# Edge-attribute scores of the last GNN layer moved out of layer 2's batch loop and computed in large chunks between layers

A Trainium2 kernel in raw Bass, reviewed for correctness before it was run.

## The reference

~~~python
import numpy as np
import jax
import jax.numpy as jnp
def _softmax(x, axis=-1):
    return jax.nn.softmax(x, axis=axis)
def _gelu(x):
    return jax.nn.gelu(x, approximate=True)
def _silu(x):
    return jax.nn.silu(x)
def _sigmoid(x):
    return jax.nn.sigmoid(x)
def _layernorm(x, axis=-1, eps=1e-05):
    m = jnp.mean(x, axis=axis, keepdims=True)
    v = jnp.var(x, axis=axis, keepdims=True)
    return (x - m) / jnp.sqrt(v + eps)
def _scatter_add(tgt, idx, src, axis=0):
    return tgt.at[idx].add(src)
def _segment_sum(src, seg, n):
    return jax.ops.segment_sum(src, seg, n)
kernel_name = 'mk_gnn_resnorm_d4_gnn_r32_6cab62'
def setup_inputs(seed: int=0):
    np.random.seed(seed)
    _w = jnp.asarray
    def _rec_inputs():
        import jax
        import jax.numpy as jnp
        _gk = jax.random.key(seed)
        x = 0.4998 + 0.2887 * jax.random.normal(jax.random.fold_in(_gk, 1), (3125, 16), jnp.float32)
        _s = jax.random.randint(jax.random.fold_in(_gk, 2), (50000,), 0, 3125, jnp.int32)
        _d = jax.random.randint(jax.random.fold_in(_gk, 3), (50000,), 0, 3125, jnp.int32)
        _loop = jnp.arange(3125, dtype=jnp.int32)
        src = jnp.concatenate([_s, _d, _loop])
        dst = jnp.concatenate([_d, _s, _loop])
        _o = jnp.argsort(dst, stable=True)
        src = src[_o]
        dst = dst[_o]
        edge_attr_16 = -0.00010739 + 0.99994 * jax.random.normal(jax.random.fold_in(_gk, 12), (103125, 16), jnp.float32)
        edge_type_8 = jax.random.randint(jax.random.fold_in(_gk, 14), (103125,), 0, 8, jnp.int32)
        edge_type_90 = jax.random.randint(jax.random.fold_in(_gk, 15), (103125,), 0, 90, jnp.int32)
        edge_weight = jax.random.uniform(jax.random.fold_in(_gk, 16), (103125,), jnp.float32, 0.0, 1)
        return (x, src, dst, edge_attr_16, edge_type_8, edge_type_90, edge_weight)
    x, src, dst, edge_attr_16, edge_type_8, edge_type_90, edge_weight = _rec_inputs()
    def _L0_gnn_setup():
        import jax, jax.numpy as jnp
        import numpy as np
        N_NODES = 3125
        key = jax.random.key(seed)
        k1, k2, k3, k4 = jax.random.split(key, 4)
        E = 100000
        D = 16
        x = jax.random.uniform(k1, (N_NODES, D), dtype=jnp.float32)
        edge_index = jax.random.randint(k2, (2, E), 0, N_NODES, dtype=jnp.int64)
        edge_probs = jax.random.uniform(k3, (E,), dtype=jnp.float32)
        weight = jnp.ones((D,), dtype=jnp.float32)
        self_loop_weight = jnp.asarray(0.1, dtype=jnp.float32)
        return {'x': x, 'edge_index': edge_index, 'edge_probs': edge_probs, 'weight': weight, 'self_loop_weight': self_loop_weight}
    _L0_gnn_all = _L0_gnn_setup()
    _L0_gnn_in = {k: v for k, v in _L0_gnn_all.items() if k in ('weight', 'self_loop_weight')}
    del _L0_gnn_all
    def _L1_gnn_setup():
        import jax, jax.numpy as jnp
        import numpy as np
        N_NODES = 15625
        N_EDGES = 156250
        D = 16
        key = jax.random.key(seed)
        k1, k2, k3, k4 = jax.random.split(key, 4)
        x = jax.random.normal(k1, (N_NODES, D), dtype=jnp.float32)
        edge_index = jax.random.randint(k2, (2, N_EDGES), 0, N_NODES, dtype=jnp.int32)
        scale = 1.0 / np.sqrt(D)
        W_l = jax.random.uniform(k3, (D, D), minval=-scale, maxval=scale, dtype=jnp.float32)
        b_l = jnp.zeros((D,), dtype=jnp.float32)
        W_r = jax.random.uniform(k4, (D, D), minval=-scale, maxval=scale, dtype=jnp.float32)
        return {'x': x, 'edge_index': edge_index, 'W_l': W_l, 'b_l': b_l, 'W_r': W_r}
    _L1_gnn_all = _L1_gnn_setup()
    _L1_gnn_in = {k: v for k, v in _L1_gnn_all.items() if k in ('W_l', 'b_l', 'W_r')}
    del _L1_gnn_all
    def _L2_gnn_setup():
        import jax, jax.numpy as jnp
        import numpy as np
        N_NODES = 3125
        N_EDGES = 31250
        MSG_DIM = 16
        HID_DIM = 16
        N_EDGE_TYPE = 8
        key = jax.random.key(seed)
        ks = jax.random.split(key, 9)
        features = jax.random.normal(ks[0], (N_NODES, HID_DIM), dtype=jnp.float32)
        edge_src = jax.random.randint(ks[1], (N_EDGES,), 0, N_NODES, dtype=jnp.int32)
        edge_dst = jax.random.randint(ks[2], (N_EDGES,), 0, N_NODES, dtype=jnp.int32)
        edge_type = jax.random.randint(ks[3], (N_EDGES,), 0, N_EDGE_TYPE, dtype=jnp.int32)
        edge_emb = jax.random.normal(ks[4], (N_EDGE_TYPE, MSG_DIM * HID_DIM), dtype=jnp.float32) * 0.1
        s = 1.0 / np.sqrt(HID_DIM)
        w_ih = jax.random.uniform(ks[5], (3 * HID_DIM, MSG_DIM), minval=-s, maxval=s, dtype=jnp.float32)
        w_hh = jax.random.uniform(ks[6], (3 * HID_DIM, HID_DIM), minval=-s, maxval=s, dtype=jnp.float32)
        b_ih = jax.random.uniform(ks[7], (3 * HID_DIM,), minval=-s, maxval=s, dtype=jnp.float32)
        b_hh = jax.random.uniform(ks[8], (3 * HID_DIM,), minval=-s, maxval=s, dtype=jnp.float32)
        return {'features': features, 'edge_src': edge_src, 'edge_dst': edge_dst, 'edge_type': edge_type, 'edge_emb': edge_emb, 'w_ih': w_ih, 'w_hh': w_hh, 'b_ih': b_ih, 'b_hh': b_hh}
    _L2_gnn_all = _L2_gnn_setup()
    _L2_gnn_in = {k: v for k, v in _L2_gnn_all.items() if k in ('edge_emb', 'w_ih', 'w_hh', 'b_ih', 'b_hh')}
    del _L2_gnn_all
    def _L3_gnn_setup():
        import jax, jax.numpy as jnp
        import numpy as np
        N, E, IN, OUT, R, B = (50000, 25000, 16, 16, 90, 30)
        key = jax.random.key(seed)
        ks = jax.random.split(key, 9)
        h = jax.random.normal(ks[0], (N, IN), dtype=jnp.float32)
        he = jax.random.normal(ks[1], (E, IN), dtype=jnp.float32)
        Ws = jax.random.normal(ks[2], (OUT, IN), dtype=jnp.float32) * 0.1
        Wa = jax.random.normal(ks[3], (1, 3 * OUT), dtype=jnp.float32) * 0.1
        weight = jax.random.normal(ks[4], (B, IN, OUT), dtype=jnp.float32) * 0.1
        w_comp = jax.random.normal(ks[5], (R, B), dtype=jnp.float32) * 0.1
        src = jax.random.randint(ks[6], (E,), 0, N)
        dst = jax.random.randint(ks[7], (E,), 0, N)
        rel_type = jax.random.randint(ks[8], (E,), 0, R)
        return {'h': h, 'he': he, 'Ws': Ws, 'Wa': Wa, 'weight': weight, 'w_comp': w_comp, 'src': src, 'dst': dst, 'rel_type': rel_type}
    _L3_gnn_all = _L3_gnn_setup()
    _L3_gnn_in = {k: v for k, v in _L3_gnn_all.items() if k in ('Ws', 'Wa', 'weight', 'w_comp')}
    del _L3_gnn_all
    return {'x': x, 'src': src, 'dst': dst, 'edge_attr_16': edge_attr_16, 'edge_type_8': edge_type_8, 'edge_type_90': edge_type_90, 'edge_weight': edge_weight, 'L0_gnn_weight': _L0_gnn_in['weight'], 'L0_gnn_self_loop_weight': _L0_gnn_in['self_loop_weight'], 'L1_gnn_W_l': _L1_gnn_in['W_l'], 'L1_gnn_b_l': _L1_gnn_in['b_l'], 'L1_gnn_W_r': _L1_gnn_in['W_r'], 'L2_gnn_edge_emb': _L2_gnn_in['edge_emb'], 'L2_gnn_w_ih': _L2_gnn_in['w_ih'], 'L2_gnn_w_hh': _L2_gnn_in['w_hh'], 'L2_gnn_b_ih': _L2_gnn_in['b_ih'], 'L2_gnn_b_hh': _L2_gnn_in['b_hh'], 'L3_gnn_Ws': _L3_gnn_in['Ws'], 'L3_gnn_Wa': _L3_gnn_in['Wa'], 'L3_gnn_weight': _L3_gnn_in['weight'], 'L3_gnn_w_comp': _L3_gnn_in['w_comp']}
def reference(x, src, dst, edge_attr_16, edge_type_8, edge_type_90, edge_weight, L0_gnn_weight, L0_gnn_self_loop_weight, L1_gnn_W_l, L1_gnn_b_l, L1_gnn_W_r, L2_gnn_edge_emb, L2_gnn_w_ih, L2_gnn_w_hh, L2_gnn_b_ih, L2_gnn_b_hh, L3_gnn_Ws, L3_gnn_Wa, L3_gnn_weight, L3_gnn_w_comp):
    import jax
    import jax.numpy as jnp
    def _L0_gnn_ref(x, edge_index, edge_probs, weight, self_loop_weight):
        import jax, jax.numpy as jnp
        import numpy as np
        N_NODES = 3125
        src = edge_index[0]
        dst = edge_index[1]
        messages = x[src] * edge_probs[:, None] * weight
        out = jax.ops.segment_sum(messages, dst, num_segments=N_NODES)
        out = out + x * self_loop_weight
        return jnp.clip(x + out, 0.0, 1.0)
    def _L1_gnn_ref(x, edge_index, W_l, b_l, W_r):
        import jax, jax.numpy as jnp
        import numpy as np
        N_NODES = 15625
        N_EDGES = 156250
        D = 16
        src = edge_index[0]
        dst = edge_index[1]
        n = x.shape[0]
        agg = jax.ops.segment_sum(x[src], dst, num_segments=n)
        cnt = jax.ops.segment_sum(jnp.ones((src.shape[0],), dtype=x.dtype), dst, num_segments=n)
        mean = agg / jnp.maximum(cnt, 1.0)[:, None]
        return mean @ W_l.T + b_l + x @ W_r.T
    def _L2_gnn_ref(features, edge_src, edge_dst, edge_type, edge_emb, w_ih, w_hh, b_ih, b_hh):
        import jax, jax.numpy as jnp
        import numpy as np
        N_NODES = 3125
        N_EDGES = 31250
        MSG_DIM = 16
        HID_DIM = 16
        N_EDGE_TYPE = 8
        n_nodes = features.shape[0]
        A = edge_emb[edge_type].reshape(-1, MSG_DIM, HID_DIM)
        h_src = features[edge_src]
        msg = jnp.einsum('emh,eh->em', A, h_src)
        m = jax.ops.segment_sum(msg, edge_dst, num_segments=n_nodes)
        gi = m @ w_ih.T + b_ih
        gh = features @ w_hh.T + b_hh
        i_r, i_z, i_n = jnp.split(gi, 3, axis=-1)
        h_r, h_z, h_n = jnp.split(gh, 3, axis=-1)
        r = jax.nn.sigmoid(i_r + h_r)
        z = jax.nn.sigmoid(i_z + h_z)
        n = jnp.tanh(i_n + r * h_n)
        h_new = (1.0 - z) * n + z * features
        return h_new
    def _L3_gnn_ref(h, he, Ws, Wa, weight, w_comp, src, dst, rel_type):
        import jax, jax.numpy as jnp
        import numpy as np
        N, E, IN, OUT, R, B = (50000, 25000, 16, 16, 90, 30)
        n_nodes, in_dim = h.shape
        num_bases, _, out_dim = weight.shape
        num_rels = w_comp.shape[0]
        V = weight.reshape(in_dim, num_bases, out_dim)
        W_rel = jnp.matmul(w_comp, V).reshape(num_rels, in_dim, out_dim)
        h_src = h[src]
        z_src = h_src @ Ws.T
        z_dst = h[dst] @ Ws.T
        z_e = he @ Ws.T
        e = jnp.concatenate([z_src, z_e, z_dst], axis=1) @ Wa.T
        msg = jnp.einsum('ei,eio->eo', h_src, W_rel[rel_type]) * e
        h_out = jax.ops.segment_sum(msg, dst, num_segments=n_nodes)
        return h_out
    edge_index = jnp.stack([src, dst])
    x = _layernorm(x + _L0_gnn_ref(x, edge_index, edge_weight, L0_gnn_weight, L0_gnn_self_loop_weight), axis=-1)
    x = _layernorm(x + _L1_gnn_ref(x, edge_index, L1_gnn_W_l, L1_gnn_b_l, L1_gnn_W_r), axis=-1)
    x = _layernorm(x + _L2_gnn_ref(x, src, dst, edge_type_8, L2_gnn_edge_emb, L2_gnn_w_ih, L2_gnn_w_hh, L2_gnn_b_ih, L2_gnn_b_hh), axis=-1)
    x = _layernorm(x + _L3_gnn_ref(x, edge_attr_16, L3_gnn_Ws, L3_gnn_Wa, L3_gnn_weight, L3_gnn_w_comp, src, dst, edge_type_90), axis=-1)
    return x
_drawn_inputs = setup_inputs
def setup_inputs(seed=0):
    import zlib
    import numpy as np
    out = dict(_drawn_inputs(seed))
    spreads = {'L0_gnn_weight': (1.0, 0.2), 'L1_gnn_b_l': (0.0, 0.1)}
    factors = {}
    for name, (base, spread) in spreads.items():
        noise = np.random.default_rng([zlib.crc32(name.encode()), seed]).standard_normal(out[name].shape)
        drawn = base * np.exp(spread * noise) if base else spread * noise
        out[name] = jnp.asarray(drawn.astype(out[name].dtype))
    for name, factor in factors.items():
        out[name] = (out[name] * factor).astype(out[name].dtype)
    return out
~~~

## The kernel before

This version passed the check below.

Parts that the change does not touch are left out, as marked.

~~~python
import concourse.bass as bass
from concourse import mybir
from contextlib import ExitStack
NODES, EDGES, D = 3125, 103125, 16
P = 128
HI = -(-NODES // P)
GROUPS = 5
BLOCKS = HI // GROUPS
SPAN = BLOCKS * P
PADDED = HI * P
TILES = -(-EDGES // P)
T = 13
FULL = EDGES // (P * T) * T
TAIL = EDGES - FULL * P
BATCHES = TILES // T
TURNS = BATCHES // 2
TYPES, RELS, BASES = 8, 90, 30
PARTS = 3
ROW3 = D + 1
CUT = 30
COLS = [PARTS * D + 1, PARTS * D, PARTS * D, PARTS * 2 * D]
STRIDE = [256, 256, 256, 512]
BANKS = [3, 3, 3, 5]
STAGES = 8
EPS = 1e-5
BY_DMA = [5, 5, 7, 7]
PICKS = [T - n for n in BY_DMA]
PICKED = max(PICKS)
TYPED = max(PICKS[2:])
BY_ACT = [12, 10, T, T]
PICK_BANKS = [2, 2, 1, 1]
PICK_STEP = [128, 128, 80, 80]
CODES = [1, 1, 2, 2]
GD = GROUPS * D
STEP2 = -(-NODES * 2 * P * T // EDGES)
STEP1 = STEP2 // 2
MARGIN = (P - STEP1) // 2
SPREAD = MARGIN + PADDED + 1
class Steps:
    def __init__(self, sem):
        self.sem, self.base, self.at, self.turn = sem, 0, 0, None
    def mark(self, ins):
        ins.then_inc(self.sem, 1)
        self.at += 1
    def value(self):
        return self.base + self.at + (0 if self.turn is None else self.turn)
def gnn_kernel(nc, a, tables, out):
    fp32, bf16, fp16, i32 = mybir.dt.float32, mybir.dt.bfloat16, mybir.dt.float16, mybir.dt.int32
    ALU, ACT, AX = mybir.AluOpType, mybir.ActivationFunctionType, mybir.AxisListType
    assert BATCHES * T == TILES and TURNS * 2 == BATCHES and BLOCKS * GROUPS == HI
    with ExitStack() as ctx:
        def sb(name, shape, dt=fp32):
            return ctx.enter_context(nc.sbuf_tensor(name, shape, dt))
        def sem(name):
            return ctx.enter_context(nc.semaphore(name))
        rows = [sb(f"row_number{k}", [P, TILES]) for k in range(3)]
        code = sb("code", [P, TILES])
        in_group = sb("in_group", [P, TILES, GROUPS], bf16)
        edge_w = sb("edge_w", [P, TILES])
        attr = sb("attr", [P, TILES, D])
        attr_score = sb("attr_score", [P, TILES])
        row_ring = sb("row_ring", [P, 2, T], i32)
        code_ring = sb("code_ring", [P, 2, T])
        gathered_rows = sb("gathered_rows", [P, 2, T, ROW3])
        onehot = sb("onehot", [P, 2, T, BLOCKS * P], bf16)
        moving = sb("moving", [P, 2, T * GROUPS * COLS[3]], bf16)
        score = sb("score", [P, T])
        own_codes = sb("own_codes", [P, 2, T])
        attr_tmp = sb("attr_tmp", [P, T, D])
        message = sb("message", [P, T, 2 * D])
        rest = sb("rest", [P, T, 2 * D])
        room = onehot[:].rearrange("p q t c -> p (q t c)")
        names = ("src", "dst", "type8", "type90", "start", "dst_f", "dst_a", "src_a", "src_code", "window")
        first = {n: room[:, 2 * k * TILES:2 * (k + 1) * TILES].bitcast(i32 if k < 5 else fp32) for k, n in enumerate(names)}
        edge_i, starts = first, first["start"]
        dst_f, dst_a, src_a, src_code, window = (first[n] for n in names[5:])
        lookup = room[:, 0:2 * GROUPS * PICKED * P].rearrange("p (q j e) -> p q j e", q=2, j=GROUPS)
        near_onehot = room[:, 2 * GROUPS * PICKED * P:(2 * GROUPS * PICKED + 2 * T) * P].rearrange("p (q t c) -> p q t c", q=2, t=T)
        lookup_typed = room[:, 0:2 * GROUPS * TYPED * P].rearrange("p (q j e) -> p q j e", q=2, j=GROUPS)
        at = 2 * GROUPS * TYPED * P
        near_onehot32 = room[:, at:at + 4 * T * P].bitcast(fp32).rearrange("p (q t c) -> p q t c", q=2, t=T)
        code_all = moving[:, :, 0:PICKED * P].bitcast(fp16)
        masked = moving[:, 0, PICKED * P:PICKED * P + 2 * PICKED * GD].bitcast(fp32)
        at = PICKED * P + 2 * PICKED * GD
        product = moving[:, 0, at:at + 2 * TYPED * D * D].bitcast(fp32)
        type_all = moving[:, 1, PICKED * P:(PICKED + 2 * TYPED) * P].bitcast(fp16).rearrange("p (q e) -> p q e", q=2)
        at = (PICKED + 2 * TYPED) * P
        type_lookup = moving[:, 1, at:at + 2 * TYPED * P].rearrange("p (q e) -> p q e", q=2)
        at += 2 * TYPED * P
        distance = moving[:, 1, at:at + T * P]
        gates = moving[:, 0, 0:2 * HI * 4 * D].bitcast(fp32).rearrange("p (h c) -> p h c", h=HI)
        type_f = [moving[:].rearrange("p q c -> p (q c)")[:, 2 * k * TILES:2 * (k + 1) * TILES].bitcast(fp32) for k in range(2)]
        source_x = sb("source_x", [P, TYPED, D])
        source_tmp = sb("source_tmp", [P, TYPED, D])
        type_raw = [sb("emb_rows", [PARTS * TYPES, D * D]), sb("wrel_by_rel", [RELS, D * D])]
        type_rest = sb("type_rest", [RELS, D * D])
        type_parts = [sb("emb_parts", [PARTS * TYPES, PARTS, D * D], bf16), sb("wrel_parts", [RELS, PARTS, D * D], bf16)]
        emb_stack = sb("emb_stack", [PARTS * TYPES, D * D], bf16)
        type_code = sb("type_code", [P, 1])
        own_part = sb("own_part", [P, PARTS])
        spread = sb("spread", [P, SPREAD])
        xparts = sb("xparts", [P, BLOCKS, PARTS, GD], bf16)
        fold = sb("fold", [COLS[0], D + 1])
        block_code = sb("block_code", [P, GROUPS])
        bounds = sb("bounds", [P, 2])
        ones = sb("ones", [P, 1])
        far = sb("far", [1, 1], i32)
        parts = sb("parts", [P, 2, T * COLS[3]], bf16)
        cat = sb("cat", [P, HI, 2 * D])
        catT = sb("catT", [P, PADDED])
        blocks = -(-TILES // P)
        codesT = catT[:, 0:3 * blocks * P // 2].bitcast(fp16).rearrange("t (k c p) -> t k c p", k=3, c=blocks)
        agg = sb("agg", [P, HI, D])
# ... lines 114 to 119 left out
        table2 = spread[:, 0:HI * TYPES * D].rearrange("p (h c) -> p h c", h=HI)
        table3 = attr[:].rearrange("p t d -> p (t d)")[:, 0:STAGES * RELS * ROW3].rearrange("p (s c) -> p s c", s=STAGES)
        diff = sb("diff", [P, P])
        ident = sb("ident", [P, P])
# ... lines 124 to 139 left out
        score_w = sb("score_w", [D, 1])
        score_wide = sb("score_wide", [P, 3, D])
        bases = sb("bases", [BASES, D, D])
        compT = sb("compT", [BASES, RELS])
        wrel_rows = sb("wrel_rows", [RELS, D * D])
        wrel = sb("wrel", [D, RELS, ROW3])
        wrel_split = moving[0:D, 1, 0:PARTS * RELS * ROW3].rearrange("i (k c) -> i k c", k=PARTS)
        w_parts12 = room[0:2 * PARTS * D, 0:RELS * ROW3]
        w_part3 = room[0:PARTS * D, RELS * ROW3:2 * RELS * ROW3]
        ident_bf = sb("ident_bf", [P, P], bf16)
        x_split = moving[:, 0, 0:HI * 2 * PARTS * D].rearrange("p (h r c) -> p h r c", h=HI, r=2)
        x_splitT = moving[:, 1, 0:PADDED]
        sums = ctx.enter_context(nc.psum_tensor("sums", [P, 5 * 512], fp32))
        nodes = ctx.enter_context(nc.psum_tensor("nodes", [P, 3, 512], fp32))
        cleared = sem("cleared")
        loaded = {n: sem(f"loaded_{n}") for n in ("dst", "src", "w", "types", "attr", "weights")}
        iota_done = sem("iota_done")
        const_done = sem("const_done")
# ... lines 158 to 220 left out
        XPOSE = -(-HI // 4)
        GATES = -(-HI // 8)
# ... lines 223 to 252 left out
        def _(sp):
# ... lines 254 to 283 left out
            for k in range(3):
                sp.wait_ge(codesT_part, 2 * (k + 1))
                codes = tables["codes"][k * TILES * P:(k + 1) * TILES * P].rearrange("(t p) -> t p", p=P)
                sp.dma_start(codes[0:whole * P, :].rearrange("(c t) p -> t c p", t=P), codesT[:, k, 0:whole, :]).then_inc(codesT_saved, 16)
                sp.dma_start(codes[whole * P:TILES, :], codesT[0:TILES - whole * P, k, whole, :]).then_inc(codesT_saved, 16)
            sp.wait_ge(codesT_saved, 96)
            sp.wait_ge(far_ready, 1)
# ... lines 291 to 346 left out
        def _(pool):
# ... lines 348 to 354 left out
            pool.reg_load(is_far, far[0:1, 0:1])
            def gather(layer, tiles, near):
                table = (a["x"], tables["rows1"], tables["rows2"], tables["rows3"])[layer]
                width = ROW3 if layer == 3 else D
# ... lines 359 to 381 left out
        def _(act):
            def evacuate(name, dst, src, done, value):
                act.wait_ge(filled, fill_no[name] + 1)
                nc.scalar.copy(dst, src).then_inc(done, 1)
                act.wait_ge(done, value)
                act.sem_inc(emptied[fill_no[name] % 3], 1)
            def transpose_out(step, rows, base):
                for g in range(XPOSE):
                    n = 128 * len(four(g))
# ... lines 391 to 393 left out
            def near_feed(layer):
                numbers = rows[max(0, layer - 1)]
                def fill(b, q):
                    near.mark(nc.scalar.copy(row_ring[:, q, :], numbers[:, bass.ds(b * T, T)]))
                    near.mark(nc.scalar.copy(code_ring[:, q, :], code[:, bass.ds(b * T, T)]))
                    act.wait_ge(near.sem, near.value())
                    act.sem_inc(ring_ready, 1)
                def windows(b, q):
# ... lines 402 to 406 left out
                    near.mark(last)
                    act.wait_ge(near.sem, near.value())
                    nc.scalar.activation(windows_of(layer)[:, q, 0:n, :].rearrange("p t c -> p (t c)"), distance[:, 0:n * P], ACT.Relu,
                                         bias=1.0, scale=-1.0).then_inc(windows_ready, 1)
# ... lines 411 to 492 left out
        def _(dve):
            step = Steps(dve_step)
            def link(ins):
                step.mark(ins)
                dve.wait_ge(step.sem, step.value())
            V = nc.vector
            for n in ("src", "type8", "type90"):
# ... lines 500 to 523 left out
            V.tensor_reduce(bounds[:, 0:1], window, AX.X, ALU.max)
            link(V.tensor_reduce(bounds[:, 1:2], window, AX.X, ALU.min))
            link(V.tensor_scalar(bounds[:, 0:1], bounds[:, 0:1], float(P), None, ALU.is_ge))
            link(V.scalar_tensor_tensor(bounds[:, 1:2], bounds[:, 1:2], 0.0, bounds[:, 0:1], ALU.is_lt, ALU.add))
            dve.sem_inc(bounds_ready, 1)
            def split_by_span(f, group, rest):
                link(V.tensor_scalar(group, f, float(SPAN), None, ALU.is_ge))
                for k in range(2, GROUPS):
                    link(V.scalar_tensor_tensor(group, f, float(SPAN * k), group, ALU.is_ge, ALU.add))
                link(V.scalar_tensor_tensor(rest, group, -float(SPAN), f, ALU.mult, ALU.add))
            dve.wait_ge(loaded["src"], 48)
            link(V.tensor_copy(rows[0][:], edge_i["src"]))
# ... lines 536 to 538 left out
            def empty(name, ins_of):
                dve.wait_ge(filled, fill_no[name] + 1)
                link(ins_of(bank(name)))
                dve.sem_inc(emptied[fill_no[name] % 3], 1)
            empty("bounds", lambda b: V.tensor_copy(far[:], b[0:1, 0:1]))
            dve.sem_inc(far_ready, 1)
            is_far = dve.alloc_register("is_far_dve")
            dve.reg_load(is_far, far[0:1, 0:1])
            near, away = Steps(near_step), Steps(far_step)
            with dve.If_eq(is_far, 0):
                V.tensor_copy(code[:], window)
# ... lines 550 to 556 left out
            dve.wait_ge(loaded["types"], 96)
            V.scalar_tensor_tensor(rows[1][:], rows[0][:], float(TYPES), edge_i["type8"], ALU.mult, ALU.add)
            link(V.scalar_tensor_tensor(rows[2][:], rows[0][:], float(RELS), edge_i["type90"], ALU.mult, ALU.add))
            dve.sem_inc(edges_ready[1], 1)
            V.tensor_copy(type_f[0], edge_i["type8"])
# ... lines 562 to 566 left out
            link(V.tensor_tensor(part_no, own_part[:, 1:2], own_part[:, 2:3], ALU.add))
            V.scalar_tensor_tensor(type_code[:], part_no, -float(TYPES), block_code[:, 0:1], ALU.mult, ALU.add)
            link(V.tensor_tensor(own_part[:, 1:2], own_part[:, 1:2], own_part[:, 2:3], ALU.subtract))
            link(V.tensor_scalar(part_no, part_no, 0.0, None, ALU.is_equal))
            dve.wait_ge(loaded["weights"], 16 * 18)
            link(V.tensor_copy(wa_wide[:], waT[:].unsqueeze(2).to_broadcast([D, 3, P])))
            dve.sem_inc(wide_ready, 1)
            V.tensor_tensor(gate_b[:, 0:2 * D], b_ih[:, 0:2 * D], b_hh[:, 0:2 * D], ALU.add)
            V.tensor_copy(gate_b[:, 2 * D:3 * D], b_ih[:, 2 * D:3 * D])
            link(V.tensor_copy(gate_b[:, 3 * D:4 * D], b_hh[:, 2 * D:3 * D]))
            empty("score_w", lambda b: V.tensor_copy(score_w[:], b[0:D, 0:1]))
            empty("score_wide", lambda b: V.tensor_copy(score_wide[:].rearrange("p k d -> p (k d)"), b[:, 0:3 * D]))
            dve.wait_ge(filled, fill_no["codes2_1"] + 1)
            dve.wait_ge(loaded["attr"], 48)
            dve.wait_ge(loaded["w"], 48)
            dve.wait_ge(x_loaded, 32)
            dve.sem_inc(taken, 2)
            dve.sem_inc(picked_taken, 2)
            dve.sem_inc(matrices_taken, 1)
            dve.sem_inc(window_taken, 2)
            def tiles_of(b, lo=0, hi=T):
                return bass.ds(b * T + lo, hi - lo)
            def own_score_product(b):
                return V.tensor_tensor(attr_tmp[:], attr[:, tiles_of(b), :],
                                       score_wide[:, 1, :].unsqueeze(1).to_broadcast([P, T, D]), ALU.mult)
            def own_score_sum(b):
                return V.tensor_reduce(attr_score[:, tiles_of(b)], attr_tmp[:], AX.X, ALU.add)
            def cut_message(layer, b, q, wait_rows, step, between, done):
                gap = [0]
                def link(ins):
                    step.mark(ins)
                    value = step.value()
                    between(gap[0])
                    gap[0] += 1
                    dve.wait_ge(step.sem, value)
                c, d = COLS[layer], 2 * D if layer == 3 else D
                par = parts[:, q, 0:T * c].rearrange("p (t c) -> p t c", t=T)
                msg = got = gathered_rows[:, q, :, 0:D]
                if layer == 2:
                    link(own_score_product(b))
                    step.mark(own_score_sum(b))
                wait_rows()
                if layer == 0:
                    msg = message[:, :, 0:D]
                    link(V.tensor_tensor(msg, got, edge_w[:, tiles_of(b)].unsqueeze(2).to_broadcast([P, T, D]), ALU.mult))
                if layer == 3:
                    msg = message[:]
                    step.mark(V.tensor_tensor(score[:], gathered_rows[:, q, :, D], attr_score[:, tiles_of(b)], ALU.add))
                    link(V.tensor_copy(message[:, :, 0:D], got))
                    link(V.tensor_tensor(message[:, :, D:2 * D], got, score[:].unsqueeze(2).to_broadcast([P, T, D]), ALU.mult))
                link(V.tensor_copy(par[:, :, 0:d], msg))
                link(V.tensor_tensor(rest[:, :, 0:d], msg, par[:, :, 0:d], ALU.subtract))
                dve.sem_inc(taken, 1)
# ... lines 620 to 623 left out
                else:
                    link(last)
                return par
            def count_column():
                for q in range(2):
                    V.memset(parts[:, q, 0:T * COLS[0]].rearrange("p (t c) -> p t c", t=T)[:, :, COLS[0] - 1], 1.0)
            def loop_of(step, turns, body):
                step.base, step.at = step.base + step.at, 0
                kind, layer = body.layer_kind
                probe = marks_of[body.layer_kind] + (2 if kind == "near" and BY_ACT[layer] < T else 0)
                with dve.Fori(0, turns) as i:
                    step.turn = i * probe
                    body(i)
                assert step.at == probe, (body.layer_kind, step.at)
                step.base, step.at, step.turn = step.base + turns * probe, 0, None
            def far_scatter(layer):
                c = COLS[layer]
                def turn(i):
                    for q in range(2):
# ... lines 643 to 647 left out
                            V.tensor_scalar(onehot[:, q, t, :], count[:], code_ring[:, q, t:t + 1], None, ALU.is_equal)
                        par = cut_message(layer, b, q,
                                          lambda: dve.wait_ge(gathered[layer][q], i * (16 * T) + 16 * T), away,
                                          lambda n: None, None)
                        V.tensor_tensor(moving[:, q, 0:T * GROUPS * c].rearrange("p (t a c) -> p t a c", t=T, a=GROUPS),
                                        par.unsqueeze(2).to_broadcast([P, T, GROUPS, c]),
                                        in_group[:, tiles_of(b), :].unsqueeze(3).to_broadcast([P, T, GROUPS, c]),
                                        ALU.mult).then_inc(moving_ready, 1)
                if layer == 0:
                    count_column()
                turn.layer_kind = ("far", layer)
                loop_of(away, TURNS, turn)
                dve.wait_ge(sums_ready, layer + 1)
                step_ = away
                d = 2 * D if layer == 3 else D
                def link(ins):
                    step_.mark(ins)
                    dve.wait_ge(step_.sem, step_.value())
                for dst, lo in ((agg, 0), (agg2, D))[:2 if layer == 3 else 1]:
                    link(V.tensor_copy(by_group(dst[:]), part_of(layer, lo)))
                    for k in range(1, PARTS):
                        link(V.tensor_tensor(by_group(dst[:]), by_group(dst[:]), part_of(layer, lo + k * d), ALU.add))
                if layer == 0:
                    counts = sums_of(0)[:, :, 0:GROUPS * COLS[0]].rearrange("p j (a c) -> p j a c", a=GROUPS)[:, :, :, COLS[0] - 1]
                    link(V.tensor_copy(inv_count[:].rearrange("p (a j) -> p j a", j=BLOCKS), counts))
                dve.sem_inc(sums_taken, 1)
            def near_scatter(layer):
                c, by_dma, n = near_width(layer), BY_DMA[layer], PICKS[layer]
                per_load = 16 * CODES[layer]
                loads = sum(16 * k * TURNS for k in CODES[:layer])
                types = (PARTS * TYPES, RELS)[layer - 2]
                lookups = BLOCKS + CODES[layer] - 1
                by_act = BY_ACT[layer]
                source, source_t = source_x[:, 0:min(n, TYPED), :], source_tmp[:, 0:min(n, TYPED), :]
                prod = product[:, 0:n * D * D] if layer >= 2 else None
                mats = matrices[:, 0:n * D * D] if layer >= 2 else None
                gaps = {0: 6, 1: 5, 2: 6, 3: 5}[layer]
                def link(ins):
                    near.mark(ins)
                    dve.wait_ge(near.sem, near.value())
                def look_up(b, q, turn, lo=0, hi=lookups):
                    if lo == 0 and hi:
                        dve.wait_ge(code_all_ready[q], turn * per_load + (loads + per_load))
                    for k in range(lo, hi):
                        if k < BLOCKS:
                            last = V.tensor_scalar(lookup_of(layer)[:, q, k, 0:n * P], code_all[:, q, 0:n * P],
                                                   block_code[:, k:k + 1], None, ALU.is_equal)
                        else:
                            last = V.tensor_scalar(type_lookup[0:types, q, 0:n * P], type_all[0:types, q, 0:n * P],
# ... lines 697 to 699 left out
                def send(b, q, turn, following):
                    def some(k):
                        for t in range(by_act + k * (T - by_act) // gaps, by_act + (k + 1) * (T - by_act) // gaps):
                            V.tensor_scalar(near_onehot[:, q, t, :], count[:, 0:P], own_codes[:, q, t:t + 1], None, ALU.is_equal)
                        if following:
                            look_up(b + 2, q, turn + 1, -(-k * lookups // gaps), -(-(k + 1) * lookups // gaps))
                    def link(ins, k):
                        near.mark(ins)
                        value = near.value()
                        some(k)
                        dve.wait_ge(near.sem, value)
                    now = b + (layer * BATCHES + 1)
                    if by_act < T:
                        near.mark(V.tensor_copy(own_codes[:, q, by_act:T], code[:, tiles_of(b, by_act)]))
                    copied = near.value()
                    dve.wait_ge(picked, now)
                    mask = masked[:, 0:n * GD]
                    V.tensor_tensor(mask.rearrange("p (t a d) -> p t a d", t=n, a=GROUPS),
                                    picked_rows(layer, q).rearrange("p t (a d) -> p t a d", a=GROUPS),
                                    in_group[:, tiles_of(b, by_dma), :].unsqueeze(3).to_broadcast([P, n, GROUPS, D]),
                                    ALU.mult).then_inc(picked_taken, 1)
                    if by_act < T:
                        dve.wait_ge(near.sem, copied)
                    some(0)
                    dve.wait_ge(picked_taken, now + 2)
                    row = gathered_rows[:, q, by_dma:T, 0:D] if layer < 2 else source
                    link(V.tensor_reduce(row, mask.rearrange("p (t a d) -> p t d a", t=n, a=GROUPS), AX.X, ALU.add), 1)
                    used = 2
                    if layer >= 2:
                        if layer == 3:
                            near.mark(V.tensor_tensor(source_t, source,
                                                      score_wide[:, 0, :].unsqueeze(1).to_broadcast([P, n, D]), ALU.mult))
                        dve.wait_ge(matrices_ready, b + ((layer - 2) * BATCHES + 1))
                        V.tensor_tensor(prod.rearrange("p (t o i) -> p t o i", t=n, o=D),
                                        mats.rearrange("p (t o i) -> p t o i", t=n, o=D),
                                        source.unsqueeze(2).to_broadcast([P, n, D, D]), ALU.mult).then_inc(matrices_taken, 1)
                        some(2)
                        dve.wait_ge(matrices_taken, b + ((layer - 2) * BATCHES + 2))
                        if layer == 3:
                            near.mark(V.tensor_reduce(gathered_rows[:, q, by_dma:T, D], source_t, AX.X, ALU.add))
                        msg = message32(layer, q)
                        link(V.tensor_reduce(msg[:, by_dma:T, 0:D],
                                             prod.rearrange("p (t o i) -> p t o i", t=n, o=D), AX.X, ALU.add), 3)
                        if layer == 2:
                            link(own_score_product(b), 4)
                            near.mark(own_score_sum(b))
                        dve.wait_ge(gathered[layer][q], turn * (16 * by_dma) + 16 * by_dma)
                        if layer == 3:
                            near.mark(V.tensor_tensor(score[:], gathered_rows[:, q, :, D], attr_score[:, tiles_of(b)], ALU.add))
                        link(V.tensor_copy(msg[:, 0:by_dma, 0:D], gathered_rows[:, q, 0:by_dma, 0:D]), gaps - 1)
                        dve.sem_inc(taken, 1)
                        if layer == 2:
                            dve.sem_inc(moving_ready, 1)
                        else:
                            V.tensor_tensor(msg[:, :, D:2 * D], msg[:, :, 0:D], score[:].unsqueeze(2).to_broadcast([P, T, D]),
                                            ALU.mult).then_inc(moving_ready, 1)
                        return
                    cut_message(layer, b, q, lambda: dve.wait_ge(gathered[layer][q], turn * (16 * by_dma) + 16 * by_dma), near,
                                lambda k: some(used + k), moving_ready)
                def add_window(b, q, turn):
                    dve.wait_ge(added, b + (layer * BATCHES + 3))
# ... lines 761 to 771 left out
                if layer == 2:
                    dve.wait_ge(table2_saved, 16)
                near.mark(V.memset(spread[:], 0.0))
                send(0, 0, 0, True)
                send(1, 1, 0, True)
                def turn(i):
                    for q in range(2):
                        add_window(i * 2 + q, q, i)
                        send(i * 2 + 2 + q, q, i + 1, True)
                turn.layer_kind = ("near", layer)
                loop_of(near, TURNS - 2, turn)
                for q in range(2):
                    add_window(BATCHES - 4 + q, q, TURNS - 2)
                    send(BATCHES - 2 + q, q, TURNS - 1, False)
                add_window(BATCHES - 2, 0, TURNS - 1)
                dve.wait_ge(window_taken, (layer + 1) * BATCHES + 1)
                add_window(BATCHES - 1, 1, TURNS - 1)
                dve.wait_ge(window_taken, (layer + 1) * BATCHES + 2)
                dve.sem_inc(spread_ready, 1)
                dve.wait_ge(sums_ready, layer + 1)
                if layer == 3:
                    for k, dst in enumerate((agg, agg2)):
                        for lo, hi in ((0, T), (T, HI)):
                            b = sums[:, 512 * (lo // T):512 * (lo // T) + (hi - lo) * 2 * D]
                            link(V.tensor_copy(dst[:, lo:hi, :], b.rearrange("p (h d) -> p h d", d=2 * D)[:, :, k * D:(k + 1) * D]))
                else:
                    d = D + 1 if layer == 0 else D
                    b = sums[:, 0:HI * d].rearrange("p (h d) -> p h d", d=d)
                    link(V.tensor_copy(agg[:], b[:, :, 0:D]))
                    if layer == 0:
                        link(V.tensor_copy(inv_count[:], b[:, :, D]))
                dve.sem_inc(sums_taken, 1)
            marks_of = {("far", 0): 10, ("far", 1): 8, ("far", 2): 12, ("far", 3): 14,
                        ("near", 0): 10, ("near", 1): 8, ("near", 2): 10, ("near", 3): 12}
            def scatter(layer):
                with dve.If_eq(is_far, 0):
                    near_scatter(layer)
                with dve.Else():
                    far_scatter(layer)
            def wide(t, n=D):
                return t.unsqueeze(1).to_broadcast([P, HI, n])
            def each(t):
                return t.unsqueeze(2).to_broadcast([P, HI, D])
            def norm(layer, ready):
                link(V.tensor_reduce(mean[:], y[:], AX.X, ALU.add))
                link(V.tensor_scalar(mean[:], mean[:], 1.0 / D, None, ALU.mult))
                link(V.tensor_tensor(y[:], y[:], each(mean[:]), ALU.subtract))
                link(V.tensor_tensor(square[:], y[:], y[:], ALU.mult))
                V.tensor_reduce(var[:], square[:], AX.X, ALU.add).then_inc(var_ready, 1)
                dve.wait_ge(std_ready, layer + 1)
                link(V.reciprocal(mean[:], var[:]))
                link(V.tensor_tensor(x, y[:], each(mean[:]), ALU.mult))
                if ready:
                    dve.sem_inc(cat_ready, 1)
            scatter(0)
            link(V.tensor_scalar(inv_count[:], inv_count[:], 1.0, None, ALU.max))
            link(V.reciprocal(inv_count[:], inv_count[:]))
            link(V.tensor_tensor(agg[:], agg[:], wide(l0_w[:]), ALU.mult))
            link(V.scalar_tensor_tensor(agg[:], x, l0_self[:], agg[:], ALU.mult, ALU.add))
            link(V.tensor_tensor(agg[:], agg[:], x, ALU.add))
            link(V.tensor_scalar(agg[:], agg[:], 0.0, 1.0, ALU.max, ALU.min))
            link(V.tensor_tensor(y[:], agg[:], x, ALU.add))
            norm(0, 1)
            scatter(1)
            link(V.tensor_tensor(cat[:, :, D:2 * D], agg[:], each(inv_count[:]), ALU.mult))
            dve.sem_inc(cat_ready, 1)
            link(V.tensor_tensor(agg[:], x, wide(l1_b[:]), ALU.add))
            dve.wait_ge(by_rel_loaded, 16)
            for k, n in enumerate((PARTS * TYPES, RELS)):
# ... lines 841 to 849 left out
                link(V.tensor_tensor(part[2], left, part[1], ALU.subtract))
            link(V.tensor_scalar(type_rest[0:PARTS * TYPES, :], type_parts[0][:, 0, :], own_part[0:PARTS * TYPES, 0:1], None, ALU.mult))
            for m in range(1, PARTS):
                to = type_rest[0:PARTS * TYPES, :] if m < PARTS - 1 else emb_stack[:]
                link(V.scalar_tensor_tensor(to, type_parts[0][:, m, :], own_part[0:PARTS * TYPES, m:m + 1],
                                            type_rest[0:PARTS * TYPES, :], ALU.mult, ALU.add))
            empty("l1_linear", lambda b: V.tensor_tensor(y[:].rearrange("p h d -> p (h d)"), b[:, 0:HI * D],
                                                         agg[:].rearrange("p h d -> p (h d)"), ALU.add))
            norm(1, 3)
            dve.wait_ge(wrel_loaded, 16)
            link(V.tensor_copy(wrel[:, :, D:ROW3], score_w[:].unsqueeze(1).to_broadcast([D, RELS, 1])))
            whole = wrel[:].rearrange("i r o -> i (r o)")
            link(V.tensor_copy(wrel_split[:, 0, :], whole))
            link(V.tensor_tensor(whole, whole, wrel_split[:, 0, :], ALU.subtract))
            link(V.tensor_copy(wrel_split[:, 1, :], whole))
            link(V.tensor_tensor(wrel_split[:, 2, :], whole, wrel_split[:, 1, :], ALU.subtract))
            dve.sem_inc(wrel_ready, 1)
            dve.wait_ge(wrel_parked, 16)
            scatter(2)
            link(V.tensor_copy(cat[:, :, D:2 * D], agg[:]))
            dve.sem_inc(cat_ready, 1)
            for g in range(GATES):
                n = min(8, HI - 8 * g)
                empty(f"l2_gates{g}", lambda b: V.tensor_tensor(
                    gates[:, 8 * g:8 * g + n, :], b[:, 0:n * 4 * D].rearrange("p (h c) -> p h c", h=n),
                    gate_b[:].unsqueeze(1).to_broadcast([P, n, 4 * D]), ALU.add))
            dve.sem_inc(gate_in, 1)
            dve.wait_ge(gate_out, 1)
            link(V.tensor_scalar(gates[:, :, 0:2 * D], gates[:, :, 0:2 * D], 0.5, 0.5, ALU.mult, ALU.add))
            link(V.tensor_tensor(agg[:], gates[:, :, 0:D], gates[:, :, 3 * D:4 * D], ALU.mult))
            V.tensor_tensor(gates[:, :, 2 * D:3 * D], gates[:, :, 2 * D:3 * D], agg[:], ALU.add).then_inc(gate_in, 1)
            dve.wait_ge(gate_out, 2)
            new = gates[:, :, 2 * D:3 * D]
            link(V.tensor_tensor(agg[:], x, new, ALU.subtract))
            link(V.tensor_tensor(agg[:], agg[:], gates[:, :, D:2 * D], ALU.mult))
            link(V.tensor_tensor(agg[:], agg[:], new, ALU.add))
            link(V.tensor_tensor(y[:], agg[:], x, ALU.add))
# ... lines 887 to 906 left out
            scatter(3)
            link(V.tensor_tensor(square[:], x, wide(score_wide[:, 2, :]), ALU.mult))
            link(V.tensor_reduce(mean[:], square[:], AX.X, ALU.add))
            link(V.tensor_tensor(agg[:], agg[:], each(mean[:]), ALU.mult))
            link(V.tensor_tensor(agg[:], agg[:], agg2[:], ALU.add))
            link(V.tensor_tensor(y[:], agg[:], x, ALU.add))
            norm(3, 6)
        @block.tensor
        def _(pe):
            def start(name):
                n = fill_no[name]
                if n >= 3:
                    pe.wait_ge(emptied[n % 3], n // 3)
                return bank(name)
            def transpose(step, rows):
                for g in range(XPOSE):
                    b = start(f"{step}_xpose{g}")
                    for k, h in enumerate(four(g)):
                        last = nc.tensor.transpose(b[0:rows, k * P:(k + 1) * P], cat[:, h, 0:rows], ident[:])
# ... lines 926 to 1077 left out
def kernel(**inputs):
# ... lines 1079 to 1084 left out
    def give(name, x):
        x = _np.ascontiguousarray(x)
        arrays[f"in_{name}"] = x
        given[name] = nc.dram_tensor(f"in_{name}", x.shape, _mybir.dt.from_np(x.dtype), kind="ExternalInput").ap()
# ... lines 1089 to 1106 left out
    tables = {
        "wrel": nc.dram_tensor("wrel_flat", (RELS * D * D,), f32).ap(),
        "codes": nc.dram_tensor("edge_codes", (3 * TILES * P,), _mybir.dt.float16).ap(),
        "wrel_split": nc.dram_tensor("wrel_split_bf16", (D, PARTS * RELS * ROW3), _mybir.dt.bfloat16).ap(),
        "rows1": nc.dram_tensor("rows1", (PADDED, D), f32).ap(),
        "rows2": nc.dram_tensor("rows2", (PADDED * TYPES, D), f32).ap(),
        "rows3": nc.dram_tensor("rows3", (PADDED * RELS, ROW3), f32).ap(),
    }
    out = nc.dram_tensor("out_0", (NODES, D), f32, kind="ExternalOutput").ap()
# ... lines 1116 to 1119 left out
~~~

## The change

The edge-attribute part of layer 3's attention score does not depend on node features, so it need not be computed 13 tiles at a time inside layer 2's scatter loop. The change computes `attr_score` in seven large VectorE chunks of `SCORED` tiles. Two run at the end of layer 0's scatter, two at the end of layer 1's, and three just before layer 2, where VectorE would otherwise wait for PE or a DMA. The products use an idle part of `moving`, so `attr_tmp` goes away, and layer 2's loop loses two VectorE instructions per batch.

~~~diff
--- before.py
+++ after.py
@@ -20,8 +20,9 @@
 CUT = 30
 COLS = [PARTS * D + 1, PARTS * D, PARTS * D, PARTS * 2 * D]
 STRIDE = [256, 256, 256, 512]
 BANKS = [3, 3, 3, 5]
+SCORED = TILES // 7
 STAGES = 8
 EPS = 1e-5
 BY_DMA = [5, 5, 7, 7]
 PICKS = [T - n for n in BY_DMA]
@@ -65,9 +66,8 @@
         onehot = sb("onehot", [P, 2, T, BLOCKS * P], bf16)
         moving = sb("moving", [P, 2, T * GROUPS * COLS[3]], bf16)
         score = sb("score", [P, T])
         own_codes = sb("own_codes", [P, 2, T])
-        attr_tmp = sb("attr_tmp", [P, T, D])
         message = sb("message", [P, T, 2 * D])
         rest = sb("rest", [P, T, 2 * D])
         room = onehot[:].rearrange("p q t c -> p (q t c)")
         names = ("src", "dst", "type8", "type90", "start", "dst_f", "dst_a", "src_a", "src_code", "window")
@@ -87,8 +87,9 @@
         at = (PICKED + 2 * TYPED) * P
         type_lookup = moving[:, 1, at:at + 2 * TYPED * P].rearrange("p (q e) -> p q e", q=2)
         at += 2 * TYPED * P
         distance = moving[:, 1, at:at + T * P]
+        attr_product = moving[:, 0, PICKED * P:PICKED * P + 2 * SCORED * D].bitcast(fp32)
         gates = moving[:, 0, 0:2 * HI * 4 * D].bitcast(fp32).rearrange("p (h c) -> p h c", h=HI)
         type_f = [moving[:].rearrange("p q c -> p (q c)")[:, 2 * k * TILES:2 * (k + 1) * TILES].bitcast(fp32) for k in range(2)]
         source_x = sb("source_x", [P, TYPED, D])
         source_tmp = sb("source_tmp", [P, TYPED, D])
@@ -585,13 +586,18 @@
             dve.sem_inc(matrices_taken, 1)
             dve.sem_inc(window_taken, 2)
             def tiles_of(b, lo=0, hi=T):
                 return bass.ds(b * T + lo, hi - lo)
-            def own_score_product(b):
-                return V.tensor_tensor(attr_tmp[:], attr[:, tiles_of(b), :],
-                                       score_wide[:, 1, :].unsqueeze(1).to_broadcast([P, T, D]), ALU.mult)
-            def own_score_sum(b):
-                return V.tensor_reduce(attr_score[:, tiles_of(b)], attr_tmp[:], AX.X, ALU.add)
+            CHUNKS = [range(0, 2), range(2, 4), (), ()]
+            def own_scores(chunks, step):
+                for k in chunks:
+                    tiles = slice(k * SCORED, (k + 1) * SCORED)
+                    product = attr_product.rearrange("p (t d) -> p t d", d=D)
+                    for ins in (lambda: V.tensor_tensor(product, attr[:, tiles, :],
+                                                        score_wide[:, 1, :].unsqueeze(1).to_broadcast([P, SCORED, D]), ALU.mult),
+                                lambda: V.tensor_reduce(attr_score[:, tiles], product, AX.X, ALU.add)):
+                        step.mark(ins())
+                        dve.wait_ge(step.sem, step.value())
             def cut_message(layer, b, q, wait_rows, step, between, done):
                 gap = [0]
                 def link(ins):
                     step.mark(ins)
@@ -601,11 +607,8 @@
                     dve.wait_ge(step.sem, value)
                 c, d = COLS[layer], 2 * D if layer == 3 else D
                 par = parts[:, q, 0:T * c].rearrange("p (t c) -> p t c", t=T)
                 msg = got = gathered_rows[:, q, :, 0:D]
-                if layer == 2:
-                    link(own_score_product(b))
-                    step.mark(own_score_sum(b))
                 wait_rows()
                 if layer == 0:
                     msg = message[:, :, 0:D]
                     link(V.tensor_tensor(msg, got, edge_w[:, tiles_of(b)].unsqueeze(2).to_broadcast([P, T, D]), ALU.mult))
@@ -656,8 +659,9 @@
                 if layer == 0:
                     count_column()
                 turn.layer_kind = ("far", layer)
                 loop_of(away, TURNS, turn)
+                own_scores(CHUNKS[layer], away)
                 dve.wait_ge(sums_ready, layer + 1)
                 step_ = away
                 d = 2 * D if layer == 3 else D
                 def link(ins):
@@ -680,9 +684,9 @@
                 by_act = BY_ACT[layer]
                 source, source_t = source_x[:, 0:min(n, TYPED), :], source_tmp[:, 0:min(n, TYPED), :]
                 prod = product[:, 0:n * D * D] if layer >= 2 else None
                 mats = matrices[:, 0:n * D * D] if layer >= 2 else None
-                gaps = {0: 6, 1: 5, 2: 6, 3: 5}[layer]
+                gaps = {0: 6, 1: 5, 2: 5, 3: 5}[layer]
                 def link(ins):
                     near.mark(ins)
                     dve.wait_ge(near.sem, near.value())
                 def look_up(b, q, turn, lo=0, hi=lookups):
@@ -739,11 +743,8 @@
                             near.mark(V.tensor_reduce(gathered_rows[:, q, by_dma:T, D], source_t, AX.X, ALU.add))
                         msg = message32(layer, q)
                         link(V.tensor_reduce(msg[:, by_dma:T, 0:D],
                                              prod.rearrange("p (t o i) -> p t o i", t=n, o=D), AX.X, ALU.add), 3)
-                        if layer == 2:
-                            link(own_score_product(b), 4)
-                            near.mark(own_score_sum(b))
                         dve.wait_ge(gathered[layer][q], turn * (16 * by_dma) + 16 * by_dma)
                         if layer == 3:
                             near.mark(V.tensor_tensor(score[:], gathered_rows[:, q, :, D], attr_score[:, tiles_of(b)], ALU.add))
                         link(V.tensor_copy(msg[:, 0:by_dma, 0:D], gathered_rows[:, q, 0:by_dma, 0:D]), gaps - 1)
@@ -787,8 +788,9 @@
                 dve.wait_ge(window_taken, (layer + 1) * BATCHES + 1)
                 add_window(BATCHES - 1, 1, TURNS - 1)
                 dve.wait_ge(window_taken, (layer + 1) * BATCHES + 2)
                 dve.sem_inc(spread_ready, 1)
+                own_scores(CHUNKS[layer], near)
                 dve.wait_ge(sums_ready, layer + 1)
                 if layer == 3:
                     for k, dst in enumerate((agg, agg2)):
                         for lo, hi in ((0, T), (T, HI)):
@@ -800,10 +802,10 @@
                     link(V.tensor_copy(agg[:], b[:, :, 0:D]))
                     if layer == 0:
                         link(V.tensor_copy(inv_count[:], b[:, :, D]))
                 dve.sem_inc(sums_taken, 1)
-            marks_of = {("far", 0): 10, ("far", 1): 8, ("far", 2): 12, ("far", 3): 14,
-                        ("near", 0): 10, ("near", 1): 8, ("near", 2): 10, ("near", 3): 12}
+            marks_of = {("far", 0): 10, ("far", 1): 8, ("far", 2): 8, ("far", 3): 14,
+                        ("near", 0): 10, ("near", 1): 8, ("near", 2): 6, ("near", 3): 12}
             def scatter(layer):
                 with dve.If_eq(is_far, 0):
                     near_scatter(layer)
                 with dve.Else():
@@ -863,8 +865,9 @@
             link(V.tensor_tensor(whole, whole, wrel_split[:, 0, :], ALU.subtract))
             link(V.tensor_copy(wrel_split[:, 1, :], whole))
             link(V.tensor_tensor(wrel_split[:, 2, :], whole, wrel_split[:, 1, :], ALU.subtract))
             dve.sem_inc(wrel_ready, 1)
+            own_scores(range(4, 7), step)
             dve.wait_ge(wrel_parked, 16)
             scatter(2)
             link(V.tensor_copy(cat[:, :, D:2 * D], agg[:]))
             dve.sem_inc(cat_ready, 1)
~~~

## The check

The check is the build for the chip, then a run in the instruction-level simulator with its race detector on. The run must end, and the outputs must be finite and agree with the reference within bounds. The ways it can end:

A. it passes
B. a data race: two accesses to the same memory (SBUF, PSUM or DRAM) that nothing orders, a PSUM bank conflict among them
C. a semaphore race: a wait that different increments can meet, or an increment or clear that is not ordered with a wait and can change what the wait sees
D. deadlock or hang: instructions wait on each other for ever, whether the build finds the cycle, the simulator stops, or the run times out
E. NaN or inf turns up in an output or on the way
F. wrong values: finite, but they differ from the reference by more than the check allows
G. a read of memory that was never written or still holds another tile's data, or an access out of bounds
H. the build refuses the kernel: no space, an operand or instruction that the hardware rules do not allow, or a check of the builder such as low-precision accumulation
I. the chip stops the program with an error

## The review, before the run

**Coverage of `attr_score` (least trusted).** The old code wrote it through `tiles_of(b)`, 62 batches of 13, which is all 806 columns. The new code writes `slice(k * SCORED, (k + 1) * SCORED)` for k = 0..6.
- `TILES` = ceil(103125/128) = 806, and the assertion `BATCHES * T == TILES` agrees, since 62 · 13 = 806.
- `SCORED = TILES // 7` = 115, and 7 · 115 = 805. The chunks `range(0, 2)`, `range(2, 4)` and `range(4, 7)` therefore write columns 0..804.
- No shown line writes column 805. The buffer is its own `sb("attr_score", [P, TILES])`, and the old code had no need to clear it.

Layer 3 reads that column. The final `send(BATCHES - 2 + q, q, TURNS - 1, False)` with q = 1 has b = 61, so `attr_score[:, tiles_of(b)]` covers columns 793..805. Unwritten SBUF holds NaN in the simulator, so `score[:, 12]` is NaN on all partitions. The multiply into `msg[:, :, D:2 * D]` carries it onward.

The one-hot matmul cannot hide it, because 0 · NaN is NaN. Every node of that window gets NaN, which passes through `agg2`, `y` and `norm(3, 6)` to the output. Column 805 is not mere padding. If each partition takes 13 consecutive edges of a batch, the 1621 tail edges fill 124 partitions, and tile 805 holds real edges on all of them.

**Scratch overlap, near path.** `attr_product` is `moving[:, 0, 1024:4704]`, inside the row of 6240.
- It overlaps `masked` (1024..2304) and `product` (2304..5376), whose visible accesses are all by VectorE. The last reduction of `masked` goes through `link`, so it is complete.
- `code_all` ends at 1024, so DMA loads of codes are disjoint. `distance` and `wrel_split` are in half 1.
- `type_f` overlaps, but `dve.wait_ge(filled, fill_no["codes2_1"] + 1)` comes before layer 0.
- `gates` and, as far as the shown lines go, `x_split` are used only after layer 2.

**Scratch overlap, far path.** `own_scores(CHUNKS[layer], away)` runs before `dve.wait_ge(sums_ready, layer + 1)`. PE may still be reading `moving[:, 0, 0:3185]` of batch 60 in layer 0. No shown line orders that read with the write, so it is a race in this branch. The drawn edges have uniformly random, sorted destinations. A margin of 39 nodes against drift of about five nodes should make `is_far` zero, so this branch should not run.

**Order inside `own_scores`.** Each instruction is marked and waited for before the next. The Trainium skill's VectorE page says same-engine program order alone does not make a read-after-write safe, so these waits matter, and they are present. The reuse of the product between chunks is covered too.

**Semaphore counts.** Layer 2's near `send` now marks three instructions: the row reduction, the message reduction and the copy. Two per turn give 6, matching `("near", 2): 6`. The far count falls from 12 to 8 for four removed marks. The new marks come after `loop_of` and enter the next `base`. The final group uses `step` outside the branch. No cross-engine semaphore count changes.

**Gaps.** Layer 2 calls `some` with 0, 1, 2, 3 and `gaps - 1` = 4. Six lookups over five gaps split at 0, 2, 3, 4, 5, 6, so each is issued once.

**Inputs.** `loaded["attr"]` and `score_wide` are waited for before layer 0. `table3` reuses `attr` only later. The broadcast shape [P, 115, D] matches the slices.

**Build.** Removing `attr_tmp` frees space, and no visible use remains. The local name `product` hides the outer view only inside `own_scores`.

**Numerics.** The written columns use the same fp32 product and reduction as before.

The doubt between E and G is how the unwritten column is reported. NaN fill makes it a NaN on the way to the output.

A 4%, B 5%, C 1%, D 1%, E 58%, F 3%, G 25%, H 2%, I 1%

Forecast: E.

## The result

The version read memory that it had not written, or went out of bounds.

~~~text
RuntimeError: Attempt to read data for sbuf tensor attr_score (id: 13) accessed memory that's partially uninitialized
~~~

## The repair

A later version passed the same check. Against the failing version:

~~~diff
--- before.py
+++ after.py
@@ -15,19 +15,19 @@
 BATCHES = TILES // T
 TURNS = BATCHES // 2
 TYPES, RELS, BASES = 8, 90, 30
 PARTS = 3
 ROW3 = D + 1
 CUT = 30
 COLS = [PARTS * D + 1, PARTS * D, PARTS * D, PARTS * 2 * D]
 STRIDE = [256, 256, 256, 512]
 BANKS = [3, 3, 3, 5]
-SCORED = TILES // 7
+SCORED = -(-TILES // 7)
 STAGES = 8
 EPS = 1e-5
 BY_DMA = [5, 5, 7, 7]
 PICKS = [T - n for n in BY_DMA]
 PICKED = max(PICKS)
 TYPED = max(PICKS[2:])
 BY_ACT = [12, 10, T, T]
 PICK_BANKS = [2, 2, 1, 1]
 PICK_STEP = [128, 128, 80, 80]
@@ -584,22 +584,23 @@
             dve.sem_inc(taken, 2)
             dve.sem_inc(picked_taken, 2)
             dve.sem_inc(matrices_taken, 1)
             dve.sem_inc(window_taken, 2)
             def tiles_of(b, lo=0, hi=T):
                 return bass.ds(b * T + lo, hi - lo)
             CHUNKS = [range(0, 2), range(2, 4), (), ()]
             def own_scores(chunks, step):
                 for k in chunks:
-                    tiles = slice(k * SCORED, (k + 1) * SCORED)
-                    product = attr_product.rearrange("p (t d) -> p t d", d=D)
+                    n = min(SCORED, TILES - k * SCORED)
+                    tiles = slice(k * SCORED, k * SCORED + n)
+                    product = attr_product[:, 0:n * D].rearrange("p (t d) -> p t d", d=D)
                     for ins in (lambda: V.tensor_tensor(product, attr[:, tiles, :],
-                                                        score_wide[:, 1, :].unsqueeze(1).to_broadcast([P, SCORED, D]), ALU.mult),
+                                                        score_wide[:, 1, :].unsqueeze(1).to_broadcast([P, n, D]), ALU.mult),
                                 lambda: V.tensor_reduce(attr_score[:, tiles], product, AX.X, ALU.add)):
                         step.mark(ins())
                         dve.wait_ge(step.sem, step.value())
             def cut_message(layer, b, q, wait_rows, step, between, done):
                 gap = [0]
                 def link(ins):
                     step.mark(ins)
                     value = step.value()
                     between(gap[0])
@@ -654,20 +655,20 @@
                                           lambda n: None, None)
                         V.tensor_tensor(moving[:, q, 0:T * GROUPS * c].rearrange("p (t a c) -> p t a c", t=T, a=GROUPS),
                                         par.unsqueeze(2).to_broadcast([P, T, GROUPS, c]),
                                         in_group[:, tiles_of(b), :].unsqueeze(3).to_broadcast([P, T, GROUPS, c]),
                                         ALU.mult).then_inc(moving_ready, 1)
                 if layer == 0:
                     count_column()
                 turn.layer_kind = ("far", layer)
                 loop_of(away, TURNS, turn)
+                dve.wait_ge(sums_ready, layer + 1)
                 own_scores(CHUNKS[layer], away)
-                dve.wait_ge(sums_ready, layer + 1)
                 step_ = away
                 d = 2 * D if layer == 3 else D
                 def link(ins):
                     step_.mark(ins)
                     dve.wait_ge(step_.sem, step_.value())
                 for dst, lo in ((agg, 0), (agg2, D))[:2 if layer == 3 else 1]:
                     link(V.tensor_copy(by_group(dst[:]), part_of(layer, lo)))
                     for k in range(1, PARTS):
                         link(V.tensor_tensor(by_group(dst[:]), by_group(dst[:]), part_of(layer, lo + k * d), ALU.add))
~~~

## Which parts matter

Each of these was run through the same check:

- only the part of the repair at lines 24 to 24 (from `SCORED = TILES // 7`) of the failing version: was refused by the build ("IndexError: slice (Some(696), Some(812), None) for dimension 1 is out of range [0, 806] for [128, 806, 16] /   line 493, in gnn_kernel: @block.vector /   line 869, in _: own_scores(range(4, 7), step)")
- only the part of the repair at lines 593 to 596 (from `tiles = slice(k * SCORED, (k + 1) * SCORED)`) of the failing version: read memory that it had not written, or went out of bounds, as before
- only the part of the repair at lines 663 to 664 (from `own_scores(CHUNKS[layer], away)`) of the failing version: read memory that it had not written, or went out of bounds, as before
- the repair without its part at lines 24 to 24 (from `SCORED = TILES // 7`) of the failing version: read memory that it had not written, or went out of bounds, as before
- the repair without its part at lines 593 to 596 (from `tiles = slice(k * SCORED, (k + 1) * SCORED)`) of the failing version: was refused by the build ("IndexError: slice (Some(696), Some(812), None) for dimension 1 is out of range [0, 806] for [128, 806, 16] /   line 493, in gnn_kernel: @block.vector /   line 869, in _: own_scores(range(4, 7), step)")
- the repair without its part at lines 663 to 664 (from `own_scores(CHUNKS[layer], away)`) of the failing version: passed the check

## Why

**The fault.** `SCORED = TILES // 7` rounds down where the chunks have to cover every column.
- `TILES` is 806, since 62 · 13 = 806 satisfies `assert BATCHES * T == TILES`. So `SCORED` is 115.
- `own_scores` writes `attr_score[:, tiles]` with `tiles = slice(k * SCORED, (k + 1) * SCORED)`.
- Layers 0 and 1 run `CHUNKS` entries `range(0, 2)` and `range(2, 4)`, and `own_scores(range(4, 7), step)` runs before `scatter(2)`. Together k goes from 0 to 6.
- The last slice is 690..804. Column 805 gets no write.

The earlier version wrote `attr_score[:, tiles_of(b)]` in layer 2 for every batch. That covered all 806 columns, 13 at a time.

**How the message comes about.** Layer 3 is the reader, through `attr_score[:, tiles_of(b)]`, in `send` on the near path and in `cut_message` on the far path. Batch 61 starts at column 61 · 13 = 793 and ends at 805. On the near path it is the last `send(BATCHES - 2 + q, q, TURNS - 1, False)`, with q = 1. Twelve of its 13 columns were written and one was not, which fits "partially uninitialized" and the named tensor `attr_score`. The simulator stops at that read, before any NaN can reach `score` or the output.

The message names neither the instruction nor the branch. Both branches read the same columns in batch 61, so the arithmetic is the same for either.

**The repair.** Two parts are needed together.
- `SCORED = -(-TILES // 7)` rounds up to 116. Seven chunks then reach 812, which covers 806 but overshoots it.
- `n = min(SCORED, TILES - k * SCORED)` and the slices built from `n` trim the last chunk to 696..805, which is 110 columns. The view `attr_product[:, 0:n * D]` and the broadcast `[P, n, D]` shrink to match.

The runs of parts agree with this. The rounding alone was refused by the build with `slice (Some(696), Some(812), None)` against `[0, 806]`. The trimming alone failed as before: with 115, `min(115, 806 - 690)` is still 115, so column 805 stays unwritten. Leaving out either of the two brings back its respective failure. The two parts cure the fault, since every column now receives its product and sum; they do not merely silence the check. The larger scratch ends at 1024 + 2 · 116 · 16 = 4736, inside the row of 6240.

**What has nothing to do with it.** Moving `dve.wait_ge(sums_ready, layer + 1)` ahead of `own_scores(CHUNKS[layer], away)` did not help alone, and the repair without it passed. It addresses a different concern on the far path: `attr_product` lies in `moving[:, 0, ...]`, which PE may still be reading for layer 0 or layer 1. The passing run without it does not prove that order safe, because no run shows whether the far branch was taken. No run shown is known to have taken that branch.

**Not settled.** Which branch produced the message, and whether the old far-path order would race, are open.

## On a chip

It would do harm: `score` for the tile in column 805 would be computed from whatever bytes lay in SBUF, and 805 · 128 = 103040 is less than the 103125 edges, so with one edge per slot at least 85 real edges sit in that column. This rests on the kernel's arithmetic; nothing shown states what unwritten SBUF holds on a chip.

## The review in hindsight

The review found the cause exactly. The deciding step was `7 · 115 = 805`, followed through to "b = 61, so `attr_score[:, tiles_of(b)]` covers columns 793..805".

It then chose E where the run gave G. The step that went wrong is "Unwritten SBUF holds NaN in the simulator, so `score[:, 12]` is NaN on all partitions", and the closing "NaN fill makes it a NaN on the way to the output". It assumed that the read itself would be let through and only its value would matter. The read in layer 3's `V.tensor_tensor(score[:], ...)` comes before any NaN result exists, so a checker that tracks unwritten bytes stops there first. The review gave this order of events 25% and did not work it out.

The claim that column 805 "is not mere padding" was made under a packing assumption. It holds for any packing with one edge per slot, since 805 columns of 128 hold only 103040 edges.

The warning about the far path, that `own_scores(CHUNKS[layer], away)` runs before the wait on `sums_ready`, matches a line of the later repair. The runs show that this line is not needed for the check.

## What to carry to other kernels

When a loop over many small batches is replaced by a few large chunks, multiply chunk count by chunk size and compare with the full extent; floor division leaves a tail unwritten unless it is exact. Ceiling division that is not exact overruns instead, which the build refused here, so the chunks must also be clipped to the extent. Here the simulator reported the gap as a refused read of never-written bytes, not as NaN in an output.
